# A change to a kernel

A Trainium2 kernel in raw Bass. Each change is traced through the code before it is run; then its result is given, and at the end why.

## The inputs

From the reference program:

~~~python
kernel_name = 'mk_xattn_ffn_d1_seqx_r8_70d7e3'
~~~

The reference program's inputs, by name, type and shape:

~~~text
x: float32 [128, 64, 128]
ctx_1024: float32 [128, 64, 128]
L0_xattn_W_diff: float32 [128, 128]
L0_xattn_b_diff: float32 [128]
L0_xattn_ln_g: float32 [128]
L0_xattn_ln_b: float32 [128]
L0_xattn_W1: float32 [512, 128]
L0_xattn_b1: float32 [512]
L0_xattn_W2: float32 [128, 512]
L0_xattn_b2: float32 [128]
L0_ffn_weight: float32 [128, 128]
L0_ffn_bias: float32 [128]
~~~

## The kernel

This version passes the check below. Parts that the changes do not touch are left out, as marked.

~~~python
from contextlib import ExitStack
import concourse.bass as bass
from concourse import mybir
F32 = mybir.dt.float32
F32R = mybir.dt.float32r
BF16 = mybir.dt.bfloat16
F16 = mybir.dt.float16
F8 = mybir.dt.float8e4
ALU = mybir.AluOpType
ACT = mybir.ActivationFunctionType
AX = mybir.AxisListType
P = 128
LN_EPS = 1e-5
PROB_EPS = 1e-8
TANH_GAIN, TANH_SHIFT = 0.499, 0.5
E4M3FN_MAX = 448.0
E4M3_SAFE = 128.0
class Chunk:
    def __init__(self, half, odd, lag, chunks):
        self.n = 2 * half + (odd - lag)
        self.pair = half + (odd - lag) // 2
        self.buf = (odd - lag) % 2
        self.live = not isinstance(half, int) or 0 <= self.n < chunks
def wait(eng, sem, count):
    if isinstance(count, int) and count <= 0:
        return
    eng.wait_ge(sem, count)
def is_chunk(k, n):
    return isinstance(k.n, int) and k.n == n
def run_steps(eng, chunks, last_lag, step):
    for n in range(chunks + last_lag):
        step(lambda lag, n=n: Chunk(n // 2, n % 2, lag, chunks))
def xattn_ffn_kernel(nc, x, ctx_in, W_diff, b_diff, ln_g, ln_b, W1, b1, W2, b2, Wf, bf, out):
    B, S, D = x.shape
    HID = W1.shape[0]
    HB = HID // P
    assert D == P and 2 * S == P
    T = B * S // P
    G = 4
    C = G * D
    NC = T // G
    EPW = 256
# ... lines 43 to 45 left out
    with ExitStack() as ctx:
        def sb(name, shape, dt=F32):
            return ctx.enter_context(nc.sbuf_tensor(name, shape, dt))
        def sem(name):
            return ctx.enter_context(nc.semaphore(name))
        bank = [ctx.enter_context(nc.psum_tensor(f"bank{i}", [P, 512], F32)) for i in range(8)]
        X = sb("X", [P, T * D])
        TQK = sb("TQK", [P, 2 * T * D])
        TQ = TQK[:, 0:T * D]
        TK = TQK[:, T * D:2 * T * D]
        F = sb("F", [P, T * D])
        PV = sb("PV", [P, T * (D + 1)])
        SUM = sb("SUM", [P, 2 * T])
        SUMQ, SUMK = SUM[:, 0:T], SUM[:, T:2 * T]
        NORM = sb("NORM", [P, 2 * T])
        RNORM = sb("RNORM", [P, 2 * T])
        GAINQ = sb("GAINQ", [P, T])
        GAINK = sb("GAINK", [P, T])
        HALFK = sb("HALFK", [P, T])
        SHIFT = sb("SHIFT", [P, T])
        NRATIO = sb("NRATIO", [P, T])
        LRATIO = sb("LRATIO", [P, T])
        VARF = NRATIO
        RSTDF = HALFK
        ident = sb("ident", [P, P])
        half_c = sb("half_c", [P, 1])
        pow_c = sb("pow_c", [P, 2 * G])
        eps_c = sb("eps_c", [P, 2 * G])
        WdT = sb("WdT", [P, D])
        W1h = sb("W1h", [P, HID], F32R)
        W1l = sb("W1l", [P, HID], F32R)
        b1c = sb("b1c", [P, HB])
        b1_raw = sb("b1_raw", [P, HB])
        W2T = sb("W2T", [P, HB * D])
        Wf_raw = sb("Wf_raw", [P, D])
        Wf8 = sb("Wf8", [P, D], F8)
        WfT = sb("WfT", [P, D], BF16)
        ident8 = sb("ident8", [P, P], F8)
        rows = sb("rows", [P, 5 * D])
        bd_r, b2_r, g_r, b_r, bf_r = (rows[:, i * D:(i + 1) * D] for i in range(5))
        sel = sb("sel", [P, P], F32R)
        bd_hl = sb("bd_hl", [P, D], F32R)
        row_mean = sb("row_mean", [P, 1])
        g_col = sb("g_col", [P, 1])
        b_col = sb("b_col", [P, 1])
        LN_c = sb("LN_c", [P, 4 * C])
        ctx_c = LN_c[:, 0:2 * C]
        q_c = sb("q_c", [P, 2 * C])
        vT_c = sb("vT_c", [P, 2 * C])
        diff_c, dT_c = q_c, vT_c
        lT_c = sb("lT_c", [P, 2 * C])
        E_c = sb("E_c", [P, 2 * C])
        hTh = sb("hTh", [P, 2 * C], F32R)
        hTl = sb("hTl", [P, 2 * C], F32R)
        xstat = sb("xstat", [P, 2 * G * 6])
        xmv = sb("xmv", [P, 2 * G * 2])
        xgap = sb("xgap", [P, 2 * G])
        xvar = sb("xvar", [P, 2 * G])
        xrstd = sb("xrstd", [P, 2 * G])
        nrden = sb("nrden", [P, 2 * G])
        sso = sb("sso", [P, 2 * G])
        ovar = sb("ovar", [P, 2 * G])
        orstd = sb("orstd", [P, 2 * G])
        hid_c = TQ[:, 0:2 * HB * C]
        h_c = q_c
        x1_c = vT_c
        xq_c = ctx_c[:, 0:C // 2].bitcast(F8)
        xqT_c = ctx_c[:, C:2 * C].bitcast(BF16)
        r16_c = LN_c[:, 2 * C:3 * C].bitcast(F16)
        Wd_raw = E_c[:, 0:D]
        W1_raw, W1u = LN_c[:, 2 * C:2 * C + HB * D], LN_c[:, 3 * C:3 * C + HID]
        W2_raw = lT_c[:, 0:HID]
        wq = [SUM[:, :], NORM[:, :], RNORM[:, :]]
        centre = E_c[:, D:2 * D]
        sel_raw = E_c[:, 2 * D:3 * D]
        VT_B, P_B = (bank[0], bank[7]), (bank[1], bank[2], bank[6])
        D_B, L_B, S_B, EP_B = bank[2], bank[3], (bank[4], bank[7]), ((bank[5], bank[6]), (bank[0], bank[1]))
        M1_B, M2_B, HT_B, XQ_B, FF_B = (bank[0], bank[1]), (bank[2], bank[3]), bank[4], bank[5], bank[6]
        def chunk(t, k, width=C):
            return t[:, bass.ds(k.n * width, width)] if not isinstance(k.n, int) else t[:, k.n * width:(k.n + 1) * width]
        def buf(t, k, width=C):
            return t[:, k.buf * width:(k.buf + 1) * width]
        def tile(t, k, i):
            return t[:, k.buf * C + i * D:k.buf * C + (i + 1) * D]
        def tanh_both(k):
            sides = TQK[:, :].rearrange("p (s c) -> p s c", s=2)
            at = k.n * C
            return sides[:, :, bass.ds(at, C)] if not isinstance(at, int) else sides[:, :, at:at + C]
        def ln_tile(side, k, i):
            at = (2 * k.buf + side) * C + i * D
            return LN_c[:, at:at + D]
        def tiles(ap):
            return ap.rearrange("p (t d) -> p t d", d=D)
        def per_tile(t, k, i=0, n=G):
            at = k.n * G + i
            return t[:, bass.ds(at, n)] if not isinstance(at, int) else t[:, at:at + n]
        def all_tile(t, k, i, width=D, stride=D):
            at = (k.n * G + i) * stride
            return t[:, bass.ds(at, width)] if not isinstance(at, int) else t[:, at:at + width]
        def over_tiles(row):
            return row.unsqueeze(1).broadcast_to([P, G, D])
        def over_features(col):
            return col.unsqueeze(2).broadcast_to([P, G, D])
        def pv_chunk(k):
            w = D + 1
            at = k.n * G * w
            ap = PV[:, bass.ds(at, G * w)] if not isinstance(at, int) else PV[:, at:at + G * w]
            return ap.rearrange("p (t w) -> p t w", w=w)[:, :, 0:D]
        wd_in, bd_in, rows_in, w_in, wf_in, consts = (
            sem("wd_in"), sem("bd_in"), sem("rows_in"), sem("w_in"), sem("wf_in"), sem("consts"))
        row_step, bd_ready, b1_ready = sem("row_step"), sem("bd_ready"), sem("b1_ready")
        br_in, sel_step, sel_ready, hl_step, bd_hl_ready = (
            sem("br_in"), sem("sel_step"), sem("sel_ready"), sem("hl_step"), sem("bd_hl_ready"))
        rows_ready, wd_ps, wd_sb, w_ps, w_sb = (
            sem("rows_ready"), sem("wd_ps"), sem("wd_sb"), sem("w_ps"), sem("w_sb"))
        b1_ps, w_done, wf_step, wf_q, wf_ps, wf_sb, fb_ready, e_zero = (
            sem("b1_ps"), sem("w_done"), sem("wf_step"), sem("wf_q"), sem("wf_ps"), sem("wf_sb"),
            sem("fb_ready"), sem("e_zero"))
        x_in = [sem(f"x_in{i}") for i in range(2)]
        ctx_sem = [sem(f"ctx_in{i}") for i in range(2)]
        x_bn, x_halves, x_terms = sem("x_bn"), sem("x_halves"), sem("x_terms")
        x_var, x_rstd, xb_ready = sem("x_var"), sem("x_rstd"), sem("xb_ready")
        q_ready, pb_ps, pq_ready = sem("q_ready"), sem("pb_ps"), sem("pq_ready")
        tanh_k, tanh_q = sem("tanh_k"), sem("tanh_q")
        vT_ps, vT_sb, P_ps, P_sb = sem("vT_ps"), sem("vT_sb"), sem("P_ps"), sem("P_sb")
        norm_step, halfk_ready, norms, lratio = sem("norm_step"), sem("halfk_ready"), sem("norms"), sem("lratio")
        kscaled = sem("kscaled")
        kpart, ln_ready, diff_ready, lr_ready = sem("kpart"), sem("ln_ready"), sem("diff_ready"), sem("lr_ready")
        dT_ps, dT_sb, lT_ps, lT_sb = sem("dT_ps"), sem("dT_sb"), sem("lT_ps"), sem("lT_sb")
        s_ps, e_ready, ep_ps, rden, f_ready = sem("s_ps"), sem("e_ready"), sem("ep_ps"), sem("rden"), sem("f_ready")
        fvar_ready, feps_ready = sem("fvar_ready"), sem("feps_ready")
        h_ready, hT_ps, hi_ready, lo_ready = sem("h_ready"), sem("hT_ps"), sem("hi_ready"), sem("lo_ready")
        m1_ps, gelu_ready, m2_ps, o_ready = sem("m1_ps"), sem("gelu_ready"), sem("m2_ps"), sem("o_ready")
        fln_ready, frstd, ovar_ready, oeps_ready, orstd_ready = (
            sem("fln_ready"), sem("frstd"), sem("ovar_ready"), sem("oeps_ready"), sem("orstd_ready"))
        xn_ready, x1_ready, x1_bn, x1_halves, x1_terms, x1_var, x1_rstd = (
            sem("xn_ready"), sem("x1_ready"), sem("x1_bn"), sem("x1_halves"), sem("x1_terms"), sem("x1_var"),
            sem("x1_rstd"))
        x1b_ready, xq_ready, xqT_ps, xqT_sb, ff_ps, r16_ready, y_ready = (
            sem("x1b_ready"), sem("xq_ready"), sem("xqT_ps"), sem("xqT_sb"), sem("ff_ps"), sem("r16_ready"),
            sem("y_ready"))
        stored = sem("stored")
        CONSTS = 8
        EARLY = NC - 2
        block = ctx.enter_context(nc.Block())
        @block.sync
        def _(sp):
            def load(k):
                wait(sp, tanh_k, k.n - 1)
                wait(sp, vT_ps, k.n - 1)
                sp.dma_start(tiles(buf(ctx_c, k)), ctx_d[k.n]).then_inc(ctx_sem[k.buf], 16)
                wait(sp, x_var, k.n - 1)
                sp.dma_start(tiles(chunk(X, k)), x_d[k.n]).then_inc(x_in[k.buf], 16)
            for n in range(2):
                load(Chunk(0, n, 0, NC))
            sp.dma_start(W1_raw.rearrange("p (j d) -> p j d", d=D),
                         W1.rearrange("(j p) d -> p j d", p=P)).then_inc(w_in, 16)
            sp.dma_start(W2_raw, W2).then_inc(w_in, 16)
            sp.dma_start(g_col[:, :], ln_g.unsqueeze(1), allow_slow_non_contiguous=True).then_inc(w_in, 16)
            sp.dma_start(b_col[:, :], ln_b.unsqueeze(1), allow_slow_non_contiguous=True).then_inc(w_in, 16)
            sp.dma_start(b1_raw[:, :], b1.rearrange("(j p) -> p j", p=P),
                         allow_slow_non_contiguous=True).then_inc(w_in, 16)
            for n in range(2, 4):
                load(Chunk(n // 2, n % 2, 0, NC))
            for row, vec in ((b2_r, b2), (g_r, ln_g), (bf_r, bf)):
                sp.dma_start(row, vec.unsqueeze(0).broadcast_to([P, D])).then_inc(rows_in, 16)
            sp.dma_start(Wf_raw[:, :], Wf).then_inc(wf_in, 16)
            for n in range(4, NC):
                load(Chunk(n // 2, n % 2, 0, NC))
            def store(k):
                wait(sp, y_ready, k.n + 1)
                sp.dma_start(out_d[k.n], tiles(chunk(F, k))).then_inc(stored, 16)
            for n in range(NC):
                store(Chunk(n // 2, n % 2, 0, NC))
            sp.wait_ge(stored, 16 * NC)
        @block.gpsimd
        def _(pool):
            pool.memset(ident[:, :], 0.0).then_inc(consts, 1)
            pool.wait_ge(consts, 1)
            pool.affine_select(out=ident[:, :], in_=ident[:, :], compare_op=ALU.not_equal, fill=1.0,
                               base=0, pattern=[[-1, P]], channel_multiplier=1).then_inc(consts, 1)
            pool.memset(pow_c[:, :], -0.5).then_inc(consts, 1)
            pool.wait_ge(consts, 3)
            pool.tensor_scalar(centre, ident[:, :], -1.0 / D, None, ALU.add).then_inc(consts, 1)
            pool.memset(eps_c[:, :], LN_EPS).then_inc(consts, 1)
            pool.tensor_copy(ident8[:, :], ident[:, :], saturate=False).then_inc(consts, 1)
            pool.memset(half_c[:, :], TANH_SHIFT).then_inc(consts, 1)
            pool.memset(PV[:, :].rearrange("p (t w) -> p t w", w=D + 1)[:, :, D:D + 1], -1.0).then_inc(consts, 1)
            def phase1(at):
# ... lines 235 to 240 left out
                if k.live:
                    pool.wait_ge(q_ready, k.n + 1)
                    if is_chunk(k, 0):
                        pool.wait_ge(br_in, 16)
                    pool.tensor_tensor(tiles(chunk(X, k)), tiles(chunk(X, k)), over_tiles(b_r),
                                       ALU.add).then_inc(xb_ready, 1)
                if is_chunk(k, 2):
                    pool.wait_ge(w_ps, 1)
                    pool.wait_ge(sel_ready, 1)
                    pool.memset(E_c[:, :], 0.0).then_inc(e_zero, 1)
            run_steps(pool, NC, 1, phase1)
            def phase2(at):
                k = at(0)
                if k.live:
                    wait(pool, dT_ps, k.n - 1)
                    if is_chunk(k, EARLY):
                        pool.wait_ge(norms, 2)
                    pool.tensor_tensor(tiles(buf(diff_c, k)), tiles(chunk(TK, k)),
                                       over_features(per_tile(GAINK, k)), ALU.mult).then_inc(kscaled, 1)
                    pool.wait_ge(kscaled, k.n + 1)
                    pool.tensor_tensor(tiles(buf(diff_c, k)), tiles(buf(diff_c, k)),
                                       over_features(per_tile(SHIFT, k)), ALU.add).then_inc(kpart, 1)
            pool.wait_ge(norms, 1)
            run_steps(pool, NC, 0, phase2)
            n = [0]
            def link(ins):
                n[0] += 1
                ins.then_inc(wf_step, 1)
                pool.wait_ge(wf_step, n[0])
            pool.wait_ge(wf_in, 16)
            link(pool.tensor_scalar(wq[0], Wf_raw[:, :], E4M3FN_MAX, -E4M3FN_MAX, ALU.min, ALU.max))
            link(pool.tensor_scalar(wq[1], wq[0], E4M3_SAFE, -E4M3_SAFE, ALU.min, ALU.max))
            link(pool.tensor_copy(Wf8[:, :], wq[1], saturate=False))
            link(pool.tensor_copy(wq[1], Wf8[:, :]))
            link(pool.tensor_scalar(wq[2], wq[0], 0.5, None, ALU.mult))
            link(pool.tensor_copy(Wf8[:, :], wq[2], saturate=False))
            link(pool.tensor_copy(wq[2], Wf8[:, :]))
            link(pool.tensor_scalar(wq[2], wq[2], 2.0, None, ALU.mult))
            link(pool.tensor_tensor(wq[0], wq[0], wq[0], ALU.mult))
            link(pool.tensor_scalar(wq[0], wq[0], E4M3_SAFE * E4M3_SAFE, None, ALU.is_gt))
            link(pool.tensor_tensor(wq[2], wq[2], wq[1], ALU.subtract))
            link(pool.tensor_tensor(wq[2], wq[2], wq[0], ALU.mult))
            pool.tensor_tensor(wq[1], wq[1], wq[2], ALU.add).then_inc(wf_q, 1)
            def phase3(at):
                k = at(4)
                if k.live:
                    pool.wait_ge(x1_ready, k.n + 1)
                    pool.tensor_tensor(tiles(chunk(F, k)), tiles(buf(x1_c, k)), over_tiles(bf_r),
                                       ALU.add).then_inc(x1b_ready, 1)
                k = at(2)
                if k.live:
                    pool.wait_ge(ovar_ready, k.n + 1)
                    wait(pool, xn_ready, k.n - 1)
                    pool.tensor_tensor(buf(ovar, k, G), buf(sso, k, G), eps_c[:, 0:G], ALU.add).then_inc(oeps_ready, 1)
                    pool.wait_ge(oeps_ready, k.n + 1)
                    pool.tensor_tensor(buf(orstd, k, G), buf(ovar, k, G), pow_c[:, 0:G], ALU.pow).then_inc(orstd_ready, 1)
                k = at(6)
                if k.live:
                    pool.wait_ge(r16_ready, k.n + 1)
                    pool.wait_ge(x1b_ready, k.n + 1)
                    pool.tensor_tensor(chunk(F, k), buf(r16_c, k), chunk(F, k), ALU.add).then_inc(y_ready, 1)
                k = at(0)
                if k.live:
                    pool.wait_ge(h_ready, k.n + 1)
                    pool.tensor_tensor(tiles(chunk(F, k)), tiles(chunk(F, k)), over_tiles(b2_r),
                                       ALU.add).then_inc(fb_ready, 1)
                k = at(3)
                if k.live:
                    pool.wait_ge(x1_var, k.n + 1)
                    wait(pool, xq_ready, k.n - 1)
                    pool.tensor_tensor(buf(xrstd, k, G), buf(xvar, k, G), pow_c[:, 0:G], ALU.pow).then_inc(x1_rstd, 1)
            late = slice(EARLY * G, NC * G)
            pool.wait_ge(fvar_ready, NC)
            pool.tensor_tensor(VARF[:, late], VARF[:, late], eps_c[:, :], ALU.add).then_inc(feps_ready, 1)
            pool.wait_ge(feps_ready, 1)
            pool.tensor_tensor(RSTDF[:, late], VARF[:, late], pow_c[:, :], ALU.pow).then_inc(frstd, 1)
            pool.wait_ge(rows_ready, 1)
            run_steps(pool, NC, 6, phase3)
        @block.scalar
        def _(act):
            act.dma_start(Wd_raw, W_diff).then_inc(wd_in, 16)
            act.dma_start(bd_r, b_diff.unsqueeze(0).broadcast_to([P, D])).then_inc(bd_in, 16)
            act.dma_start(b_r, ln_b.unsqueeze(0).broadcast_to([P, D])).then_inc(br_in, 16)
            act.wait_ge(wd_ps, 1)
            act.activation(WdT[:, :], bank[6][:, 0:D], ACT.Copy).then_inc(wd_sb, 1)
            def phase1(at):
                k = at(0)
                if k.live:
                    act.wait_ge(ctx_sem[k.buf], 16 * (k.pair + 1))
                    for i in range(G):
                        last = act.activation(all_tile(TK, k, i), tile(ctx_c, k, i), ACT.Tanh,
                                              accum_out=per_tile(SUMK, k, i, 1))
                    last.then_inc(tanh_k, 1)
                    act.wait_ge(vT_ps, k.n + 1)
                    wait(act, P_ps, k.n - 1)
                    act.activation(buf(vT_c, k), VT_B[k.buf][:, :], ACT.Copy).then_inc(vT_sb, 1)
                k = at(1)
                if k.live:
                    act.wait_ge(P_ps, k.n + 1)
                    if is_chunk(k, 0):
                        act.wait_ge(consts, CONSTS)
                    act.activation(pv_chunk(k), tiles(P_B[k.n % 3][:, :]), ACT.Copy).then_inc(P_sb, 1)
                k = at(2)
                if k.live:
                    act.wait_ge(q_ready, k.n + 1)
                    for i in range(G):
                        last = act.activation(all_tile(TQ, k, i), all_tile(F, k, i), ACT.Tanh,
                                              accum_out=per_tile(SUMQ, k, i, 1))
                    last.then_inc(tanh_q, 1)
                if is_chunk(k, 0):
# ... lines 351 to 354 left out
                    act.activation(W2T[:, :], bank[4][:, :], ACT.Copy).then_inc(w_sb, 1)
            run_steps(act, NC, 2, phase1)
            act.preload_act_table_set("natural_log_exp_and_others")
            def upper_half(h):
                act.wait_ge(hT_ps, h.n + 1)
                wait(act, m1_ps, HB * (h.n - 1))
                act.activation(buf(hTh, h), HT_B[:, :], ACT.Copy).then_inc(hi_ready, 1)
            def phase2(at):
# ... lines 363 to 372 left out
                if k.live:
                    act.wait_ge(s_ps, k.n + 1)
                    wait(act, ep_ps, k.n - 1)
                    for h in range(2):
                        rows_h = slice(h * S, (h + 1) * S)
                        last = act.activation(tiles(buf(E_c, k))[rows_h, :, rows_h],
                                              tiles(S_B[k.buf][:, :])[rows_h, :, rows_h],
                                              ACT.Exp, scale=-float(D) ** -0.5)
                    last.then_inc(e_ready, 1)
# ... lines 382 to 399 left out
                if is_chunk(k, EARLY - 1):
# ... lines 401 to 404 left out
                    act.activation(RSTDF[:, cols], VARF[:, cols], ACT.Exp, scale=-0.5).then_inc(frstd, 1)
            act.wait_ge(w_done, 1)
            act.wait_ge(b1_ready, 1)
            act.wait_ge(e_zero, 1)
            run_steps(act, NC, 3, phase2)
            def phase3(at):
                h, m, o, q = at(0), at(1), at(2), at(5)
                def gelu(j):
                    if m.live:
                        act.wait_ge(m1_ps, HB * m.n + (j + 1))
                        if j == 0:
                            wait(act, m2_ps, m.n - 1)
                        act.activation(buf(hid_c, m, HB * C)[:, j * C:(j + 1) * C], M1_B[j % 2][:, :], ACT.Gelu,
                                       bias=b1c[:, j:j + 1]).then_inc(gelu_ready, 1)
                gelu(0)
                gelu(1)
                if is_chunk(m, 0):
                    act.wait_ge(wf_ps, 1)
                    act.activation(WfT[:, :], bank[7][:, 0:D], ACT.Copy).then_inc(wf_sb, 1)
                if h.live and not is_chunk(h, 0):
                    upper_half(h)
                if o.live:
                    act.wait_ge(o_ready, o.n + 1)
                    wait(act, oeps_ready, o.n - 1)
                    for i in range(G):
                        last = act.activation(all_tile(TK, o, i), all_tile(F, o, i), ACT.Square,
                                              scale=float(D) ** -0.5,
                                              accum_out=sso[:, o.buf * G + i:o.buf * G + i + 1])
                    last.then_inc(ovar_ready, 1)
                gelu(2)
                gelu(3)
                if q.live:
                    act.wait_ge(xqT_ps, q.n + 1)
                    wait(act, ff_ps, q.n - 1)
                    act.activation(buf(xqT_c, q), XQ_B[:, :], ACT.Copy).then_inc(xqT_sb, 1)
                    act.wait_ge(ff_ps, q.n + 1)
                    wait(act, y_ready, q.n - 1)
                    act.activation(buf(r16_c, q), FF_B[:, :], ACT.Copy).then_inc(r16_ready, 1)
            run_steps(act, NC, 5, phase3)
        @block.vector
        def _(dve):
            def centre_row(row, steps_before):
                n = steps_before
                dve.tensor_reduce(row_mean[:, :], row, AX.X, ALU.add).then_inc(row_step, 1)
                dve.wait_ge(row_step, n + 1)
                dve.tensor_scalar(row_mean[:, :], row_mean[:, :], 1.0 / D, None, ALU.mult).then_inc(row_step, 1)
                dve.wait_ge(row_step, n + 2)
                return dve.tensor_scalar(row, row, row_mean[:, :], None, ALU.subtract)
            def split_row(row, hl, steps_before):
                n = steps_before
                dve.tensor_copy(hl, row).then_inc(hl_step, 1)
                dve.wait_ge(hl_step, n + 1)
                low = hl[S:P, :]
                return dve.tensor_tensor(low, row[S:P, :], low.bitcast(F32), ALU.subtract)
# ... lines 459 to 464 left out
            dve.wait_ge(bd_in, 16)
            centre_row(bd_r, 0).then_inc(bd_ready, 1)
            dve.wait_ge(bd_ready, 1)
            split_row(bd_r, bd_hl[:, :], 0).then_inc(bd_hl_ready, 1)
            def stats_terms(k, taken, halves):
                st = xstat[:, k.buf * G * 6:(k.buf + 1) * G * 6].rearrange("p (t s) -> p t s", s=6)
                mv = xmv[:, k.buf * G * 2:(k.buf + 1) * G * 2].rearrange("p (t s) -> p t s", s=2)
                gap = buf(xgap, k, G)
                dve.wait_ge(taken, k.n + 1)
                dve.tensor_tensor(mv, st[:, :, 1:3], st[:, :, 4:6], ALU.add)
                dve.tensor_tensor(gap, st[:, :, 1], st[:, :, 4], ALU.subtract).then_inc(halves, 1)
            def stats_halves(k, halves, terms):
                mv = xmv[:, k.buf * G * 2:(k.buf + 1) * G * 2].rearrange("p (t s) -> p t s", s=2)
                gap = buf(xgap, k, G)
                dve.wait_ge(halves, k.n + 1)
                dve.scalar_tensor_tensor(out=gap, in0=gap, scalar=0.25, in1=gap, op0=ALU.mult, op1=ALU.mult)
                dve.tensor_scalar(mv[:, :, 1], mv[:, :, 1], 1.0 / D, LN_EPS, ALU.mult, ALU.add)
                dve.tensor_scalar(mv[:, :, 0], mv[:, :, 0], 0.5, None, ALU.mult).then_inc(terms, 1)
            def stats_var(k, terms, done):
                mv = xmv[:, k.buf * G * 2:(k.buf + 1) * G * 2].rearrange("p (t s) -> p t s", s=2)
                dve.wait_ge(terms, k.n + 1)
                dve.tensor_tensor(buf(xvar, k, G), buf(xgap, k, G), mv[:, :, 1], ALU.add).then_inc(done, 1)
            def take_norms(first, end, part):
                cols, n = slice(first * G, end * G), 2 * part
# ... lines 489 to 491 left out
                dve.tensor_scalar(norm, sums, TANH_GAIN, TANH_SHIFT * D + PROB_EPS,
                                  ALU.mult, ALU.add).then_inc(norm_step, 1)
                dve.wait_ge(norm_step, n + 1)
                dve.reciprocal(rnorm, norm).then_inc(norm_step, 1)
# ... lines 496 to 504 left out
            def phase1(at):
                s, q, r = at(0), at(1), at(3)
                if s.live:
                    dve.wait_ge(x_in[s.buf], 16 * (s.pair + 1))
                    for i in range(G):
                        last = dve.bn_stats(xstat[:, (s.buf * G + i) * 6:(s.buf * G + i + 1) * 6], all_tile(X, s, i))
                    last.then_inc(x_bn, 1)
                if r.live:
                    dve.wait_ge(tanh_q, r.n + 1)
                    dve.wait_ge(pb_ps, r.n + 1)
                    dve.tensor_tensor(chunk(F, r), P_B[r.n % 3][:, :], chunk(F, r), ALU.add).then_inc(pq_ready, 1)
                if is_chunk(q, NC - 1):
                    dve.wait_ge(w_sb, 1)
                    dve.scalar_tensor_tensor(out=W1l[:, :], in0=bank[3][:, :], scalar=g_col[:, 0:1],
                                             in1=W1h[:, :].bitcast(F32), op0=ALU.mult,
                                             op1=ALU.subtract).then_inc(w_done, 1)
                if s.live:
                    wait(dve, q_ready, s.n - 1)
# ... lines 523 to 525 left out
                if q.live:
                    dve.wait_ge(x_rstd, q.n + 1)
                    for i in range(G):
                        m = (q.buf * G + i) * 2
                        last = dve.tensor_scalar(all_tile(F, q, i), all_tile(X, q, i), xmv[:, m:m + 1],
                                                 xrstd[:, q.buf * G + i:q.buf * G + i + 1], ALU.subtract, ALU.mult)
                    last.then_inc(q_ready, 1)
                if is_chunk(r, EARLY - 1):
                    take_norms(0, EARLY, 0)
                    dve.wait_ge(b1_ps, 1)
                    dve.tensor_tensor(b1c[:, :], bank[5][:, 0:HB], b1_raw[:, :], ALU.add).then_inc(b1_ready, 1)
            run_steps(dve, NC, 3, phase1)
            take_norms(EARLY, NC, 1)
            def take_h(h):
                wait(dve, hT_ps, h.n - 1)
                dve.tensor_tensor(tiles(buf(h_c, h)), tiles(chunk(F, h)), over_features(per_tile(RSTDF, h)),
                                  ALU.mult).then_inc(h_ready, 1)
            def phase2(at):
                k = at(0)
                if k.live:
                    dve.wait_ge(kpart, k.n + 1)
                    for i in range(G):
                        last = dve.scalar_tensor_tensor(out=tile(diff_c, k, i), in0=all_tile(TQ, k, i),
                                                        scalar=per_tile(GAINQ, k, i, 1),
                                                        in1=tile(diff_c, k, i), op0=ALU.mult, op1=ALU.add)
                    last.then_inc(diff_ready, 1)
                    dve.wait_ge(ln_ready, k.n + 1)
                    if is_chunk(k, 0):
                        dve.wait_ge(lratio, 1)
                    for i in range(G):
                        last = dve.scalar_tensor_tensor(out=ln_tile(1, k, i), in0=ln_tile(0, k, i),
                                                        scalar=per_tile(LRATIO, k, i, 1), in1=ln_tile(1, k, i),
                                                        op0=ALU.add, op1=ALU.subtract)
                    last.then_inc(lr_ready, 1)
                k = at(2)
                if k.live:
# ... lines 562 to 568 left out
                    for i in range(G):
                        ep = EP_B[k.buf][i // 2][:, (i % 2) * EPW:(i % 2) * EPW + D]
                        last = dve.scalar_tensor_tensor(out=all_tile(F, k, i), in0=ep,
                                                        scalar=nrden[:, k.buf * G + i:k.buf * G + i + 1],
                                                        in1=all_tile(F, k, i), op0=ALU.mult, op1=ALU.add)
                    last.then_inc(f_ready, 1)
                if is_chunk(k, NC - 2):
                    dve.wait_ge(frstd, 1)
                    take_h(Chunk(0, 0, 0, NC))
                    dve.wait_ge(rows_in, 16 * 3)
                    centre_row(b2_r, 2).then_inc(rows_ready, 1)
            dve.wait_ge(pq_ready, NC)
            run_steps(dve, NC, 2, phase2)
            def output(o):
                if o.live:
                    dve.wait_ge(m2_ps, o.n + 1)
                    dve.wait_ge(fb_ready, o.n + 1)
                    dve.tensor_tensor(chunk(F, o), M2_B[o.buf][:, :], chunk(F, o), ALU.add).then_inc(o_ready, 1)
            def residual(x1):
                if x1.live:
                    dve.wait_ge(orstd_ready, x1.n + 1)
                    for i in range(G):
                        last = dve.scalar_tensor_tensor(out=all_tile(F, x1, i), in0=all_tile(F, x1, i),
                                                        scalar=orstd[:, x1.buf * G + i:x1.buf * G + i + 1],
                                                        in1=g_r, op0=ALU.mult, op1=ALU.mult)
                    last.then_inc(xn_ready, 1)
                    dve.wait_ge(xn_ready, x1.n + 1)
                    wait(dve, x1b_ready, x1.n - 1)
                    wait(dve, xq_ready, x1.n - 1)
                    dve.tensor_tensor(buf(x1_c, x1), chunk(X, x1), chunk(F, x1), ALU.add).then_inc(x1_ready, 1)
            def phase3(at):
                h, mlp, o, x1, q = at(0), at(1), at(2), at(3), at(4)
                if is_chunk(h, 2):
                    dve.wait_ge(frstd, 2)
                if h.live and not is_chunk(h, 0):
                    take_h(h)
                if mlp.live:
                    output(o)
                    residual(x1)
                else:
                    residual(x1)
                    output(o)
                if q.live:
                    wait(dve, xqT_ps, q.n - 1)
                    dve.wait_ge(x1_rstd, q.n + 1)
                if x1.live:
                    dve.wait_ge(x1_ready, x1.n + 1)
                    for i in range(G):
                        at_i = x1.buf * G + i
                        last = dve.bn_stats(xstat[:, at_i * 6:at_i * 6 + 6], tile(x1_c, x1, i))
                    last.then_inc(x1_bn, 1)
                if q.live:
                    for i in range(G):
                        m = (q.buf * G + i) * 2
                        last = dve.tensor_scalar(tile(xq_c, q, i), tile(x1_c, q, i), xmv[:, m:m + 1],
                                                 xrstd[:, q.buf * G + i:q.buf * G + i + 1],
                                                 ALU.subtract, ALU.mult, saturate=False)
                    last.then_inc(xq_ready, 1)
                if x1.live:
                    wait(dve, x1_rstd, x1.n - 1)
                    stats_terms(x1, x1_bn, x1_halves)
                if h.live:
                    dve.wait_ge(hi_ready, h.n + 1)
                    dve.tensor_tensor(buf(hTl, h), HT_B[:, :], buf(hTh, h).bitcast(F32),
                                      ALU.subtract).then_inc(lo_ready, 1)
                if x1.live:
                    stats_halves(x1, x1_halves, x1_terms)
                    stats_var(x1, x1_terms, x1_var)
            dve.wait_ge(xb_ready, NC)
            run_steps(dve, NC, 4, phase3)
        @block.tensor
        def _(pe):
            pe.wait_ge(consts, CONSTS)
            pe.wait_ge(wd_in, 16)
            pe.matmul(bank[6][:, 0:D], Wd_raw, centre, start=True, stop=True).then_inc(wd_ps, 1)
            def phase1(at):
                k = at(0)
                if k.live:
                    pe.wait_ge(ctx_sem[k.buf], 16 * (k.pair + 1))
                    wait(pe, vT_sb, k.n - 1)
                    for i in range(G):
                        last = pe.transpose(VT_B[k.buf][:, i * D:(i + 1) * D], tile(ctx_c, k, i), ident[:, :])
                    last.then_inc(vT_ps, 1)
                k = at(1)
                if k.live:
# ... lines 654 to 657 left out
                    for i in range(G):
                        last = pe.matmul(P_B[k.n % 3][:, i * D:(i + 1) * D], tile(vT_c, k, i), WdT[:, :],
                                         start=(i == 0), stop=False, skip_group_check=True)
                    last.then_inc(P_ps, 1)
                k = at(2)
                if k.live:
                    if is_chunk(k, 0):
                        pe.wait_ge(bd_hl_ready, 1)
                        pe.wait_ge(sel_ready, 1)
                    pe.wait_ge(P_sb, k.n + 1)
                    pe.matmul(P_B[k.n % 3][:, :], sel[:, :], over_tiles(bd_hl[:, :]), start=False, stop=True,
                              skip_group_check=True).then_inc(pb_ps, 1)
                k = at(1)
                if is_chunk(k, 1):
# ... lines 672 to 676 left out
                    last.then_inc(w_ps, 1)
            run_steps(pe, NC, 2, phase1)
            pe.wait_ge(w_sb, 1)
            for j in range(HB):
                last = pe.matmul(bank[5][:, j:j + 1], W1u[:, j * D:(j + 1) * D], b_col[:, :], start=True, stop=True)
            last.then_inc(b1_ps, 1)
            def phase2(at):
                k = at(2)
                if k.live:
                    pe.wait_ge(e_ready, k.n + 1)
                    wait(pe, f_ready, k.n - 1)
                    for i in range(G):
                        o = (i % 2) * EPW
                        last = pe.matmul(EP_B[k.buf][i // 2][:, o:o + D + 1], tile(E_c, k, i),
                                         all_tile(PV, k, i, D + 1, D + 1), start=True, stop=True)
                    last.then_inc(ep_ps, 1)
                k = at(1)
                if k.live:
# ... lines 695 to 697 left out
                    for i in range(G):
                        last = pe.matmul(S_B[k.buf][:, i * D:(i + 1) * D], tile(lT_c, k, i), tile(dT_c, k, i),
                                         start=True, stop=True)
                    last.then_inc(s_ps, 1)
                k = at(0)
                if k.live:
                    pe.wait_ge(diff_ready, k.n + 1)
                    wait(pe, dT_sb, k.n)
                    for i in range(G):
                        last = pe.transpose(D_B[:, i * D:(i + 1) * D], tile(diff_c, k, i), ident[:, :])
                    last.then_inc(dT_ps, 1)
                    pe.wait_ge(lr_ready, k.n + 1)
# ... lines 710 to 713 left out
            pe.wait_ge(pq_ready, NC)
            pe.wait_ge(w_done, 1)
            run_steps(pe, NC, 2, phase2)
            def phase3(at):
                h, m, q = at(0), at(1), at(5)
                def mlp1(j):
# ... lines 720 to 731 left out
                def mlp2(j):
                    if m.live:
                        if j == 0:
                            wait(pe, o_ready, m.n - 1)
                        pe.wait_ge(gelu_ready, HB * m.n + (j + 1))
                        for i in range(G):
                            last = pe.matmul(M2_B[m.buf][:, i * D:(i + 1) * D],
                                             buf(hid_c, m, HB * C)[:, j * C + i * D:j * C + (i + 1) * D],
                                             W2T[:, j * D:(j + 1) * D], start=(j == 0 and i == 0), stop=(j == HB - 1),
                                             skip_group_check=True)
                        if j == HB - 1:
                            last.then_inc(m2_ps, 1)
                mlp1(0)
                mlp1(1)
                if is_chunk(m, 0):
                    pe.wait_ge(wf_q, 1)
                    pe.transpose(bank[7][:, 0:D], wq[1], ident[:, :]).then_inc(wf_ps, 1)
                if q.live:
                    pe.wait_ge(xq_ready, q.n + 1)
                    wait(pe, xqT_sb, q.n)
                if h.live:
                    pe.wait_ge(h_ready, h.n + 1)
                    wait(pe, lo_ready, h.n)
                    wait(pe, hi_ready, h.n)
# ... lines 756 to 758 left out
                if q.live:
                    for i in range(G):
                        last = pe.matmul(XQ_B[:, i * D:(i + 1) * D], tile(xq_c, q, i), ident8[:, :],
                                         start=True, stop=True)
                    last.then_inc(xqT_ps, 1)
                mlp2(0)
                mlp1(2)
# ... lines 766 to 769 left out
                if q.live:
                    if is_chunk(q, 0):
                        pe.wait_ge(wf_sb, 1)
                    pe.wait_ge(xqT_sb, q.n + 1)
                    wait(pe, r16_ready, q.n)
                    for i in range(G):
                        last = pe.matmul(FF_B[:, i * D:(i + 1) * D], tile(xqT_c, q, i), WfT[:, :],
                                         start=True, stop=True)
                    last.then_inc(ff_ps, 1)
            pe.wait_ge(e_ready, NC)
            run_steps(pe, NC, 5, phase3)
_INS = ['x', 'ctx_1024', 'L0_xattn_W_diff', 'L0_xattn_b_diff', 'L0_xattn_ln_g', 'L0_xattn_ln_b', 'L0_xattn_W1',
        'L0_xattn_b1', 'L0_xattn_W2', 'L0_xattn_b2', 'L0_ffn_weight', 'L0_ffn_bias']
def kernel(**inputs):
# ... lines 784 to 789 left out
    for name in _INS:
        a = _np.ascontiguousarray(inputs[name])
        arrays[f"in_{name}_dram"] = a
        args.append(nc.dram_tensor(f"in_{name}_dram", a.shape, _mybir.dt.from_np(a.dtype), kind="ExternalInput").ap())
    shape = arrays["in_x_dram"].shape
    args.append(nc.dram_tensor("out_0_dram", shape, _mybir.dt.float32, kind="ExternalOutput").ap())
# ... lines 796 to 799 left out
~~~

## The check

Each version is built for the chip and then run in the instruction-level simulator with its race detector on. The run must end, and the outputs must be finite and agree with the reference within bounds. A version can fail by a data race, a semaphore race, a deadlock, NaN or inf, wrong values, a read of memory that it has not written, or a refusal by the build. The simulator fills memory that was never written with NaN and refuses most reads of bytes that still belong to an earlier tile.

## Change 1, to the kernel above

~~~diff
--- before.py
+++ after.py
@@ -77,12 +77,12 @@
         b1c = sb("b1c", [P, HB])
         b1_raw = sb("b1_raw", [P, HB])
         W2T = sb("W2T", [P, HB * D])
-        Wf_raw = sb("Wf_raw", [P, D])
         Wf8 = sb("Wf8", [P, D], F8)
         WfT = sb("WfT", [P, D], BF16)
         ident8 = sb("ident8", [P, P], F8)
         rows = sb("rows", [P, 5 * D])
         bd_r, b2_r, g_r, b_r, bf_r = (rows[:, i * D:(i + 1) * D] for i in range(5))
+        Wf_raw = bd_r
         sel = sb("sel", [P, P], F32R)
         bd_hl = sb("bd_hl", [P, D], F32R)
         row_mean = sb("row_mean", [P, 1])
@@ -108,7 +108,6 @@
         orstd = sb("orstd", [P, 2 * G])
         hid_c = TQ[:, 0:2 * HB * C]
         h_c = q_c
-        x1_c = vT_c
         xq_c = ctx_c[:, 0:C // 2].bitcast(F8)
         xqT_c = ctx_c[:, C:2 * C].bitcast(BF16)
         r16_c = LN_c[:, 2 * C:3 * C].bitcast(F16)
@@ -158,9 +157,11 @@
             sem("br_in"), sem("sel_step"), sem("sel_ready"), sem("hl_step"), sem("bd_hl_ready"))
         rows_ready, wd_ps, wd_sb, w_ps, w_sb = (
             sem("rows_ready"), sem("wd_ps"), sem("wd_sb"), sem("w_ps"), sem("w_sb"))
-        b1_ps, w_done, wf_step, wf_q, wf_ps, wf_sb, fb_ready, e_zero = (
+        b1_ps, w_done, wf_step, wf_q, wf_ps, wf_sb, e_zero = (
             sem("b1_ps"), sem("w_done"), sem("wf_step"), sem("wf_q"), sem("wf_ps"), sem("wf_sb"),
-            sem("fb_ready"), sem("e_zero"))
+            sem("e_zero"))
+        b2_added = [sem(f"b2_added{i}") for i in range(3)]
+        bf_added = [sem(f"bf_added{i}") for i in range(3)]
         x_in = [sem(f"x_in{i}") for i in range(2)]
         ctx_sem = [sem(f"ctx_in{i}") for i in range(2)]
         x_bn, x_halves, x_terms = sem("x_bn"), sem("x_halves"), sem("x_terms")
@@ -181,9 +182,8 @@
         xn_ready, x1_ready, x1_bn, x1_halves, x1_terms, x1_var, x1_rstd = (
             sem("xn_ready"), sem("x1_ready"), sem("x1_bn"), sem("x1_halves"), sem("x1_terms"), sem("x1_var"),
             sem("x1_rstd"))
-        x1b_ready, xq_ready, xqT_ps, xqT_sb, ff_ps, r16_ready, y_ready = (
-            sem("x1b_ready"), sem("xq_ready"), sem("xqT_ps"), sem("xqT_sb"), sem("ff_ps"), sem("r16_ready"),
-            sem("y_ready"))
+        xq_ready, xqT_ps, xqT_sb, ff_ps, r16_ready, y_ready = (
+            sem("xq_ready"), sem("xqT_ps"), sem("xqT_sb"), sem("ff_ps"), sem("r16_ready"), sem("y_ready"))
         stored = sem("stored")
         CONSTS = 8
         EARLY = NC - 2
@@ -209,9 +209,10 @@
                 load(Chunk(n // 2, n % 2, 0, NC))
             for row, vec in ((b2_r, b2), (g_r, ln_g), (bf_r, bf)):
                 sp.dma_start(row, vec.unsqueeze(0).broadcast_to([P, D])).then_inc(rows_in, 16)
-            sp.dma_start(Wf_raw[:, :], Wf).then_inc(wf_in, 16)
             for n in range(4, NC):
                 load(Chunk(n // 2, n % 2, 0, NC))
+            sp.wait_ge(bd_hl_ready, 1)
+            sp.dma_start(Wf_raw, Wf).then_inc(wf_in, 16)
             def store(k):
                 wait(sp, y_ready, k.n + 1)
                 sp.dma_start(out_d[k.n], tiles(chunk(F, k))).then_inc(stored, 16)
@@ -268,7 +269,7 @@
                 ins.then_inc(wf_step, 1)
                 pool.wait_ge(wf_step, n[0])
             pool.wait_ge(wf_in, 16)
-            link(pool.tensor_scalar(wq[0], Wf_raw[:, :], E4M3FN_MAX, -E4M3FN_MAX, ALU.min, ALU.max))
+            link(pool.tensor_scalar(wq[0], Wf_raw, E4M3FN_MAX, -E4M3FN_MAX, ALU.min, ALU.max))
             link(pool.tensor_scalar(wq[1], wq[0], E4M3_SAFE, -E4M3_SAFE, ALU.min, ALU.max))
             link(pool.tensor_copy(Wf8[:, :], wq[1], saturate=False))
             link(pool.tensor_copy(wq[1], Wf8[:, :]))
@@ -282,11 +283,10 @@
             link(pool.tensor_tensor(wq[2], wq[2], wq[0], ALU.mult))
             pool.tensor_tensor(wq[1], wq[1], wq[2], ALU.add).then_inc(wf_q, 1)
             def phase3(at):
-                k = at(4)
-                if k.live:
-                    pool.wait_ge(x1_ready, k.n + 1)
-                    pool.tensor_tensor(tiles(chunk(F, k)), tiles(buf(x1_c, k)), over_tiles(bf_r),
-                                       ALU.add).then_inc(x1b_ready, 1)
+                k = at(0)
+                if k.live:
+                    pool.wait_ge(h_ready, k.n + 1)
+                    pool.dma_start(tiles(chunk(F, k)), over_tiles(b2_r), accum_op=ALU.add).then_inc(b2_added[k.n % 3], 16)
                 k = at(2)
                 if k.live:
                     pool.wait_ge(ovar_ready, k.n + 1)
@@ -294,16 +294,10 @@
                     pool.tensor_tensor(buf(ovar, k, G), buf(sso, k, G), eps_c[:, 0:G], ALU.add).then_inc(oeps_ready, 1)
                     pool.wait_ge(oeps_ready, k.n + 1)
                     pool.tensor_tensor(buf(orstd, k, G), buf(ovar, k, G), pow_c[:, 0:G], ALU.pow).then_inc(orstd_ready, 1)
-                k = at(6)
-                if k.live:
-                    pool.wait_ge(r16_ready, k.n + 1)
-                    pool.wait_ge(x1b_ready, k.n + 1)
-                    pool.tensor_tensor(chunk(F, k), buf(r16_c, k), chunk(F, k), ALU.add).then_inc(y_ready, 1)
-                k = at(0)
-                if k.live:
-                    pool.wait_ge(h_ready, k.n + 1)
-                    pool.tensor_tensor(tiles(chunk(F, k)), tiles(chunk(F, k)), over_tiles(b2_r),
-                                       ALU.add).then_inc(fb_ready, 1)
+                k = at(4)
+                if k.live:
+                    pool.wait_ge(xq_ready, k.n + 1)
+                    pool.dma_start(tiles(chunk(F, k)), over_tiles(bf_r), accum_op=ALU.add).then_inc(bf_added[k.n % 3], 16)
                 k = at(3)
                 if k.live:
                     pool.wait_ge(x1_var, k.n + 1)
@@ -315,7 +309,7 @@
             pool.wait_ge(feps_ready, 1)
             pool.tensor_tensor(RSTDF[:, late], VARF[:, late], pow_c[:, :], ALU.pow).then_inc(frstd, 1)
             pool.wait_ge(rows_ready, 1)
-            run_steps(pool, NC, 6, phase3)
+            run_steps(pool, NC, 4, phase3)
         @block.scalar
         def _(act):
             act.dma_start(Wd_raw, W_diff).then_inc(wd_in, 16)
@@ -582,7 +576,7 @@
             def output(o):
                 if o.live:
                     dve.wait_ge(m2_ps, o.n + 1)
-                    dve.wait_ge(fb_ready, o.n + 1)
+                    dve.wait_ge(b2_added[o.n % 3], 16 * (o.n // 3 + 1))
                     dve.tensor_tensor(chunk(F, o), M2_B[o.buf][:, :], chunk(F, o), ALU.add).then_inc(o_ready, 1)
             def residual(x1):
                 if x1.live:
@@ -593,11 +587,14 @@
                                                         in1=g_r, op0=ALU.mult, op1=ALU.mult)
                     last.then_inc(xn_ready, 1)
                     dve.wait_ge(xn_ready, x1.n + 1)
-                    wait(dve, x1b_ready, x1.n - 1)
-                    wait(dve, xq_ready, x1.n - 1)
-                    dve.tensor_tensor(buf(x1_c, x1), chunk(X, x1), chunk(F, x1), ALU.add).then_inc(x1_ready, 1)
+                    dve.tensor_tensor(chunk(F, x1), chunk(X, x1), chunk(F, x1), ALU.add).then_inc(x1_ready, 1)
+            def result(y):
+                if y.live:
+                    dve.wait_ge(r16_ready, y.n + 1)
+                    dve.wait_ge(bf_added[y.n % 3], 16 * (y.n // 3 + 1))
+                    dve.tensor_tensor(chunk(F, y), buf(r16_c, y), chunk(F, y), ALU.add).then_inc(y_ready, 1)
             def phase3(at):
-                h, mlp, o, x1, q = at(0), at(1), at(2), at(3), at(4)
+                h, mlp, o, x1, q, y = at(0), at(1), at(2), at(3), at(4), at(6)
                 if is_chunk(h, 2):
                     dve.wait_ge(frstd, 2)
                 if h.live and not is_chunk(h, 0):
@@ -615,12 +612,12 @@
                     dve.wait_ge(x1_ready, x1.n + 1)
                     for i in range(G):
                         at_i = x1.buf * G + i
-                        last = dve.bn_stats(xstat[:, at_i * 6:at_i * 6 + 6], tile(x1_c, x1, i))
+                        last = dve.bn_stats(xstat[:, at_i * 6:at_i * 6 + 6], all_tile(F, x1, i))
                     last.then_inc(x1_bn, 1)
                 if q.live:
                     for i in range(G):
                         m = (q.buf * G + i) * 2
-                        last = dve.tensor_scalar(tile(xq_c, q, i), tile(x1_c, q, i), xmv[:, m:m + 1],
+                        last = dve.tensor_scalar(tile(xq_c, q, i), all_tile(F, q, i), xmv[:, m:m + 1],
                                                  xrstd[:, q.buf * G + i:q.buf * G + i + 1],
                                                  ALU.subtract, ALU.mult, saturate=False)
                     last.then_inc(xq_ready, 1)
@@ -634,8 +631,9 @@
                 if x1.live:
                     stats_halves(x1, x1_halves, x1_terms)
                     stats_var(x1, x1_terms, x1_var)
+                result(y)
             dve.wait_ge(xb_ready, NC)
-            run_steps(dve, NC, 4, phase3)
+            run_steps(dve, NC, 6, phase3)
         @block.tensor
         def _(pe):
             pe.wait_ge(consts, CONSTS)
~~~

### Trace

1. The diff, hunk by hunk.
 - `Wf_raw` loses its own tensor and becomes `bd_r`, columns 0:D of `rows`.
 - The name `x1_c` (over `vT_c`) goes.
 - `fb_ready` goes; `b2_added[0..2]` and `bf_added[0..2]` arrive.
 - `x1b_ready` goes.
 - SP: the Wf load moves behind the chunk loads and a wait on `bd_hl_ready`.
 - Pool: the first `link` reads the alias.
 - Pool phase3: the b2 and bf adds become accumulating DMAs into `F`; the y add leaves; last lag 6 becomes 4.
 - DVE `output` waits on `b2_added`.
 - DVE `residual` writes x1 into `F`, loses two waits, and `result` is new.
 - `bn_stats` and the xq `tensor_scalar` read `F`.
 - `result(y)` closes each DVE step; last lag 4 becomes 6.

2. Sizes. `wq[0]` is `SUM`, 2T wide, and takes a D-wide tile, so T=64, NC=16 and EARLY=14. SBUF shrinks by 512 bytes per partition. Semaphores rise by four net.

3. Alias `Wf_raw = bd_r`. Can Wf land while b_diff is still needed? `centre_row(bd_r, 0)` is followed by a wait on `bd_ready`. `split_row` copies the row, waits `hl_step`, then its `tensor_tensor` reads `row[S:P, :]` and carries `bd_hl_ready`. That is the last printed reader, and PE uses `bd_hl`. `sp.wait_ge(bd_hl_ready, 1)` therefore orders the load after the readers. The alias is defined after `rows`, and Pool reads it after `wf_in` 16. The other row slices occupy other columns.

4. Can the moved load hang? It sits behind the loads for chunks 4..15, which wait on phase-1 counts only; `bd_hl_ready` comes from DVE's preamble. Pool wants `wf_in` only after its phase 2. No store precedes it on SP. There is no cycle.

5. Operands of the new DMAs. `pool.dma_start(tiles(chunk(F, k)), over_tiles(b2_r), accum_op=ALU.add)`: both sides are fp32 in SBUF, [128, 4, 128]. The destination names each element once; the source repeats with step 0. The Trainium skill ties accumulation during DMA to the GpSimd path, allows a repeating source, and warns that another write of the same bytes in between is lost. That warning makes ordering the question for each chunk of `F`.

6. b2 DMA, chunk k. Before it, `take_h(k)` reads F and increments `h_ready`; Pool waits k+1. ACT's variance readers are covered by Pool's `fvar_ready` NC wait. `b2_r` is centred before `rows_ready`, on which Pool waited; `bf_r` follows from DVE's `rows_in` 48 before that. After it, `output(k)` waits `b2_added[k % 3] >= 16*(k//3+1)`: chunk 0 asks sem 0 for 16, chunk 7 asks sem 1 for 48, chunk 15 asks sem 0 for 96. Increments on sem 0 come from chunks 0,3,..,15, six of them, 96 in all. The full count is awaited before the write.

7. Can two DMAs on one `b2_added` be in flight, letting partial increments satisfy a wait? Chunk k+3 is issued after `h_ready` k+4, raised by `take_h(k+3)` at DVE step k+3. `output(k)` ran at step k+2, after its wait passed. `take_h(0)` alone is early, in phase 2, and has no predecessor. So each semaphore's earlier DMA is consumed before the next starts.

8. bf DMA, chunk k. Readers of x1 in F are `bn_stats` at step k+3 and `tensor_scalar` at step k+4, the last raising `xq_ready`. Pool's DMA waits `xq_ready` k+1, so normalisation sees x1 without bf, as before. `result(k)` at step k+6 waits `bf_added[k % 3]`. Chunk k+3's DMA needs `xq_ready` k+4, from step k+7, after `result(k)`. ACT's Square of F precedes `orstd_ready`, hence `residual`. The same semaphore argument holds with one step to spare.

9. Waits removed in `residual`. `x1b_ready` and `xq_ready` protected the two-slot `x1_c`, which no longer exists; each chunk of F is its own region. Did `xq_ready` also guard `xmv` or `xstat`? The reader of `xmv` for chunk k-2 is an earlier DVE instruction. `stats_terms(k)` waits `x1_bn`, raised by a later DVE instruction; the Trainium skill gives VectorE's queue as strict FIFO, and the intervening `x1_ready` and `x1_bn` waits separate reader and writer. `xstat` of chunk k-2 was consumed before `x1_halves`, already awaited. Pool keeps `wait(pool, xq_ready, k.n - 1)` for `xrstd`.

10. In-place adds. `residual` waits `xn_ready` before adding X into F, and `bn_stats` waits `x1_ready`. `result` reads `r16_c` after `r16_ready`; ACT refills that slot after `y_ready` of chunk q-2, now raised by DVE after the read. SP's store waits `y_ready`. The arithmetic is r16 + (x1 + bf), same as before.

11. Deadlock, middle step n=8. DVE: `output(6)` needs the b2 DMA of Pool step 6 and m2 of PE step 7; `residual(5)` needs `orstd_ready` of Pool step 7; xq(4) needs `x1_rstd` of Pool step 7; `lo` needs `hi_ready` 9 from ACT step 8; `result(2)` needs r16 of chunk 2 from ACT step 7, fed by PE step 7 with xq(2) from DVE step 6. ACT step 7 waits `y_ready` 1, chunk 0, from DVE step 6. Pool step 8: `h_ready` 9 early in DVE step 8, `ovar_ready` 7 after `output(6)`, `xq_ready` 5 before `x1_var` 6, matching DVE order. Every dependence points back or earlier within the step.

12. Start and tail. `residual` and `output` swap when `mlp` is dead, and Pool has already issued what each needs. DVE runs steps 0..21, so y reaches 15 at 21; Pool runs 0..19, so bf covers 15. ACT's last r16 is at step 20, needing `y_ready` 14, chunk 13, from DVE step 19, which itself needs no ACT step later than 18.

13. Left out, among others: parts of phase1, phase2, phase3, mlp1, take_norms. Whether any names a removed semaphore cannot be read there.

14. Weighing. No fault was found. The riskiest new access is the accumulating DMA on F; it is closed by `pool.wait_ge(xq_ready, k.n + 1)` before and `dve.wait_ge(bf_added[y.n % 3], 16 * (y.n // 3 + 1))` after, with three semaphores enough for the lags. The forecast is a pass, with residual risk in how the build treats an SBUF-to-SBUF accumulate.

Verdict before the run: it passes the check (chance of passing: 84 in 100).

### Result

The version passed the check. It also gave the right result on a Trainium2 chip.

## Why change 1 passed

A near version failed with a semaphore race:

~~~text
SemaphoreRace: DVE (I-2173) waits for semaphore $126 b2_added0 >= 16, which can be met by Pool (I-361) (incremented it to 16) and also by Pool (I-365) (incremented it to 32): on hardware the wait may pass after either.
~~~

From that version to this one:

~~~diff
--- before.py
+++ after.py
@@ -161,6 +161,6 @@
             sem("b1_ps"), sem("w_done"), sem("wf_step"), sem("wf_q"), sem("wf_ps"), sem("wf_sb"),
             sem("e_zero"))
-        b2_added = [sem(f"b2_added{i}") for i in range(2)]
-        bf_added = [sem(f"bf_added{i}") for i in range(2)]
+        b2_added = [sem(f"b2_added{i}") for i in range(3)]
+        bf_added = [sem(f"bf_added{i}") for i in range(3)]
         x_in = [sem(f"x_in{i}") for i in range(2)]
         ctx_sem = [sem(f"ctx_in{i}") for i in range(2)]
@@ -287,5 +287,5 @@
                 if k.live:
                     pool.wait_ge(h_ready, k.n + 1)
-                    pool.dma_start(tiles(chunk(F, k)), over_tiles(b2_r), accum_op=ALU.add).then_inc(b2_added[k.buf], 16)
+                    pool.dma_start(tiles(chunk(F, k)), over_tiles(b2_r), accum_op=ALU.add).then_inc(b2_added[k.n % 3], 16)
                 k = at(2)
                 if k.live:
@@ -298,5 +298,5 @@
                 if k.live:
                     pool.wait_ge(xq_ready, k.n + 1)
-                    pool.dma_start(tiles(chunk(F, k)), over_tiles(bf_r), accum_op=ALU.add).then_inc(bf_added[k.buf], 16)
+                    pool.dma_start(tiles(chunk(F, k)), over_tiles(bf_r), accum_op=ALU.add).then_inc(bf_added[k.n % 3], 16)
                 k = at(3)
                 if k.live:
@@ -577,5 +577,5 @@
                 if o.live:
                     dve.wait_ge(m2_ps, o.n + 1)
-                    dve.wait_ge(b2_added[o.buf], 16 * (o.pair + 1))
+                    dve.wait_ge(b2_added[o.n % 3], 16 * (o.n // 3 + 1))
                     dve.tensor_tensor(chunk(F, o), M2_B[o.buf][:, :], chunk(F, o), ALU.add).then_inc(o_ready, 1)
             def residual(x1):
@@ -592,5 +592,5 @@
                 if y.live:
                     dve.wait_ge(r16_ready, y.n + 1)
-                    dve.wait_ge(bf_added[y.buf], 16 * (y.pair + 1))
+                    dve.wait_ge(bf_added[y.n % 3], 16 * (y.n // 3 + 1))
                     dve.tensor_tensor(chunk(F, y), buf(r16_c, y), chunk(F, y), ALU.add).then_inc(y_ready, 1)
             def phase3(at):
~~~

The near version broke by sharing one completion semaphore between two accumulating DMAs that can be in flight together. In DVE's phase 3, `take_h(h)` runs before `output(o)`, with `o = at(2)`. At step 2, `take_h(2)` raises `h_ready` to 3, and Pool may issue chunk 2's b2 DMA before `output(0)` has waited.

With two semaphores, chunks 0 and 2 both add 16 to `b2_added0`. The message says this: DVE waits for >= 16, met by I-361 (to 16) and by I-365 (to 32). The chunks behind those ids are likely 0 and 2.

`b2_added[k.n % 3]` makes chunk 3 the next user. Its DMA needs `h_ready` 4 from `take_h(3)` at step 3, after `output(0)` at step 2 has passed its wait.

The bf side has the same margin. With two semaphores, chunk k+2's DMA follows `xq_ready` k+3, raised at step k+6 before `result(k)` at the end of that step, so it would likely race too (not run). With three, chunk k+3 waits for `xq_ready` k+4 at step k+7.

The rule comes from the message and the Trainium skill: with two DMAs in flight on one semaphore, the later DMA's engine increments can fill the earlier one's count. The near version on a chip is not run.

The trace in hindsight. Step 7 decided it: chunk k+3's DMA follows `take_h(k+3)` at step k+3, while `output(k)` passed its wait at step k+2. Step 8 repeats this for bf, steps k+7 and k+6. Step 6's claim that ACT's variance readers are covered by `fvar_ready` rests on left-out lines, as does any unseen user of `bd_r` in step 3 and of removed names in step 13. The pass settles for the build and simulator the doubt over the SBUF-to-SBUF accumulate, and the chip's right result settles it there.

To carry over. When DMA completions rotate over a few semaphores, find the consumer's wait and the trigger of the next DMA on the same semaphore, in the program order of the engine that does both. Add a semaphore if that trigger can come before the wait and is not ordered after the increments that the wait counts either.
